# A change to a kernel

A Trainium2 kernel in raw Bass. Each change is traced through the code before it is run; then its result is given, and at the end why.

## The inputs

From the reference program:

~~~python
kernel_name = 'mk_cond_resid_d4_seqx_r8_0c6b38'
~~~

The reference program's inputs, by name, type and shape:

~~~text
x: float32 [32, 32, 256]
itok_B_0_7: int32 [32]
fside_8xS_0: float32 [8, 32]
itok_B_1_198: int32 [32]
itok_Bx257_0_4111: int32 [32, 257]
itok_B_37_3939: int32 [32]
itok_B_0_6: int32 [32]
L0_cond_weights: float32 [8, 32, 32]
L1_cond_weights: float32 [200, 32, 32]
L2_cond_Wq: float32 [256, 256]
L2_cond_Wk: float32 [128, 256]
L2_cond_Wv: float32 [128, 256]
L2_cond_Wo: float32 [256, 256]
L2_cond_q_norm_scale: float32 [32]
L2_cond_k_norm_scale: float32 [32]
L2_cond_k_blocks: float32 [4112, 4, 16, 32]
L2_cond_v_blocks: float32 [4112, 4, 16, 32]
L3_cond_W: float32 [256, 256]
L3_cond_A: float32 [8, 16, 256]
L3_cond_Bm: float32 [8, 256, 16]
L3_cond_scalings: float32 [8]
~~~

## The kernel

This version passes the check below. Parts that the changes do not touch are left out, as marked.

~~~python
import concourse.bass as bass
from concourse import mybir
from contextlib import ExitStack
import numpy as np
B, T, D = 32, 32, 256
TOK = B * T
NT = TOK // 128
BT = 128 // T
S0, S1 = 8, 200
H, G, HD = 8, 4, 32
BLK, WIN, NBLK = 16, 128, 257
NPOOL = 16 * NBLK
NSLOT = (WIN - 1 + T + BLK - 2) // BLK + 1
NKEY = NSLOT * BLK
HK = NKEY // 2
BR = 128 // NSLOT
RT = (B + BR - 1) // BR
RP = [min(BR, B - j * BR) * NSLOT for j in range(RT)]
NR = B * NSLOT
NA, RANK = 8, 16
SCALE = 256.0 ** -0.5
EPS = 1e-6
BIG = float(2.0 ** 100)
MAGIC = 1.5 * 2.0 ** 23
TWO_PI_HI = 6.28125
TWO_PI_LO = float(2 * np.pi - 6.28125)
PI_SAFE = 3.1415925
COLS_A = [("batch_in_tile", BT), ("channel", 1), ("read_batch", RT * B), ("slot", RT), ("read_row", RT),
          ("write_batch", B), ("half", 1), ("write_row", 1), ("offset", 8), ("code", 1), ("adapter", 1),
          ("index", 1), ("group_parity", 2), ("inv_freq", 16), ("half_sign", 32), ("subject", 2), ("same_channel", 32), ("other_parity", 2)]
COLS_B = [("ident", 128), ("iota", 128), ("later", 128), ("distance", NKEY), ("same_token", 128)]
def columns(table):
    at, out = 0, {}
    for name, n in table:
        out[name] = (at, at + n)
        at += n
    return out, at
AT_A, WA = columns(COLS_A)
AT_B, WB = columns(COLS_B)
# ... lines 40 to 42 left out
    v["batch_in_tile"] = (p[:, None] // T == np.arange(BT)[None]).astype(np.float32)
# ... lines 44 to 72 left out
def build(nc, x, index_rows, fside, table, w0, w1, wqkvT_in, woT_in, norm_scales, kblocks, vblocks, w3T_in,
          aT_in, bT_in, scaling_rows, const_a, const_b, out):
    f32, bf16, i32 = mybir.dt.float32, mybir.dt.bfloat16, mybir.dt.int32
    ALU, ACT, AX = mybir.AluOpType, mybir.ActivationFunctionType, mybir.AxisListType
# ... lines 77 to 82 left out
    ctx = ExitStack()
    with ctx:
        def sb(name, shape, dt=f32):
            return ctx.enter_context(nc.sbuf_tensor(name, shape, dt))
        def sem(name):
            return ctx.enter_context(nc.semaphore(name))
        ca = sb("ca", [128, WA])
        cb = sb("cb", [128, WB])
        def A_(name):
            return ca[:, AT_A[name][0]:AT_A[name][1]]
        def B_(name):
            return cb[:, AT_B[name][0]:AT_B[name][1]]
        ident = B_("ident")
        spread = sb("spread", [128, BT, 128], bf16)
        vec_i = sb("vec_i", [128, 4, B], i32)
        vec = sb("vec", [128, 4, B])
        tokv = sb("tokv", [128, 4, NT])
        idx1f = sb("idx1f", [128, NT])
        idx1 = sb("idx1", [128, NT], i32)
        rkv = sb("rkv", [128, 4, RT])
# ... lines 103 to 116 left out
        bias = sb("bias", [128, NT])
# ... lines 118 to 120 left out
        nscale = sb("nscale", [128, 2, HD])
# ... lines 122 to 124 left out
        dist = sb("dist", [128, 2, NKEY])
        maskb = sb("maskb", [128, NT, NKEY], bf16)
# ... lines 127 to 134 left out
        early = kz[:, :, :].rearrange("p j n -> p (j n)")
# ... lines 136 to 151 left out
        OH = sb("OH", [128, BLK, NR])
        KT = sb("KT", [128, B, NKEY])
        VT = sb("VT", [128, B, NKEY])
# ... lines 155 to 159 left out
        def squares(n, count):
            return (sq_a, sq_b)[n // (NT // 2)][:, n % (NT // 2):n % (NT // 2) + count, :]
# ... lines 162 to 167 left out
        pick4 = eq[:, 512:640].rearrange("p (v n b) -> p v n b", v=4, b=BT)
        pick0 = vflat[:, 3584:5632].rearrange("p (k n) -> p k n", k=2)
        turn = vflat[:, 3840:4352].rearrange("p (k n i) -> p k n i", k=2, n=2 * NT)
        red = vflat[:, 4352:4864].rearrange("p (k n i) -> p k n i", k=2, n=2 * NT)
        ang = vflat[:, 4864:5120].rearrange("p (n i) -> p n i", n=2 * NT)
        vz, kzc = kz, vraw
        NQB = 4
        QB = early[:, 0:NQB * 1024].rearrange("p (k b g q) -> p k b g q", k=NQB, b=BT, g=2)
        kflat = kraw[:, :, :].rearrange("p j n -> p (j n)")
        def carve(at, n):
            return kflat[:, at:at + n], at + n
        P_, at = carve(0, 3 * 2 * NKEY)
        P = P_.rearrange("p (k g c) -> p k g c", k=3, g=2)
        PT_, at = carve(at, 2 * 512)
        PT = PT_.rearrange("p (k n) -> p k n", k=2)
        V2_, at = carve(at, 4 * 256)
        V2 = V2_.rearrange("p (k n) -> p k n", k=4)
        QT_, at = carve(at, B * 2 * T)
        QT = QT_.rearrange("p (b q) -> p b q", b=B)
        woT_, at = carve(at, 2 * D)
        woT = woT_.rearrange("p (h o) -> p h o", h=2)
        x3T_, at = carve(at, 256)
        x3T = x3T_.rearrange("p (c t) -> p c t", c=2)
        xam, at = carve(at, 128)
        oT = sb("oT", [128, 2, 128])
        nmax = sb("nmax", [128, B, 2])
        rsum = sb("rsum", [128, B, 2])
        rinv = sb("rinv", [128, B, 2])
        bank = [ctx.enter_context(nc.psum_tensor(f"bank{i}", [128, 512], f32)) for i in range(8)]
        s_vec = sem("s_vec")
        s_ca = sem("s_ca")
        s_cb = sem("s_cb")
        s_x = [sem("s_x0"), sem("s_x1")]
        s_w0 = sem("s_w0")
        s_small = sem("s_small")
# ... lines 203 to 229 left out
        v_max = sem("v_max")
        v_v2 = sem("v_v2")
        v_norm = sem("v_norm")
# ... lines 233 to 237 left out
        v_live = sem("v_live")
        a_oh = sem("a_oh")
        p_hit = sem("p_hit")
        s_wo = sem("s_wo")
        g_zk = sem("g_zk")
        g_zv = sem("g_zv")
        g_qb = sem("g_qb")
        a_ot = sem("a_ot")
        a_x3t = sem("a_x3t")
        a_same = sem("a_same")
        a_trig = sem("a_trig")
        a_wrow = sem("a_wrow")
        a_xt = sem("a_xt")
# ... lines 251 to 254 left out
        a_qt = sem("a_qt")
        a_t1 = sem("a_t1")
        a_exp = sem("a_exp")
        a_pt = sem("a_pt")
# ... lines 259 to 266 left out
        p_t1 = sem("p_t1")
        p_s = sem("p_s")
        p_v2 = sem("p_v2")
        p_pt = sem("p_pt")
        p_o = sem("p_o")
# ... lines 272 to 275 left out
        PICK_BANK = [0, 1]
        L0_BANK = [3, 4]
        L1_BANK = [5, 6]
        XT_BANK = [7, 2]
        Z_BANK = [4, 5, 6]
        QT_BANK = [0, 1]
        T1_BANK = [2, 3, 7, 4, 5, 6]
        S_BANK = [0, 1, 2]
        PT_BANK = [3, 4]
        V2_BANK, O_BANK, TAIL_BANK = 5, 6, 7
        NT1 = 2 * BLK
        HITS = {0: range(0, 4), 1: range(4, 8), 2: range(8, 12), 3: range(12, 16)}
        def t1_dst(k):
            return (VT if k < BLK else KT)[:, :, NSLOT * (k % BLK):NSLOT * (k % BLK) + NSLOT]
        def t1_src(k):
            return bank[T1_BANK[k % 6]][:, 0:NR].rearrange("p (b s) -> p b s", b=B)
        OH_DVE = 12
        def clear_args(dst, raw, j):
            r = RP[j]
            return (dst[0:r, j, :].rearrange("p (o g d) -> p g o d", g=G, o=BLK),
                    raw[0:r, j, :].rearrange("p (g o d) -> p g o d", g=G, o=BLK),
                    keep[0:r, j, :].unsqueeze(1).unsqueeze(3).broadcast_to([r, G, BLK, HD]))
        block = ctx.enter_context(nc.Block())
        @block.sync
        def _(sp):
            sp.dma_start(vec_i[:, :, :], index_rows.partition_broadcast(128)).then_inc(s_vec, 16)
            sp.dma_start(ca[:, :], const_a).then_inc(s_ca, 16)
            sp.dma_start(w0_sb[:, :, :], w0.rearrange("(k s) c d -> (s c) k d", k=2)).then_inc(s_w0, 16)
            sp.dma_start(fside_sb[:, :, :], fside.rearrange("s (a d) -> s a d", a=1).broadcast_to([S0, BT, HD]))\
                .then_inc(s_w0, 16)
            sp.dma_start(xs[:, 0:4, :], x_rows[:, 0:4, :]).then_inc(s_x[0], 16)
            sp.dma_start(xs[:, 4:8, :], x_rows[:, 4:8, :]).then_inc(s_x[1], 16)
            sp.dma_start(cb[:, :], const_b).then_inc(s_cb, 16)
            sp.dma_start(wqkvT[:, :, :], wqkvT_in).then_inc(s_wqkv, 16)
            sp.dma_start(nscale[:, :, :], norm_scales.partition_broadcast(128)).then_inc(s_small, 16)
            sp.dma_start(scal[:, :], scaling_rows).then_inc(s_small, 16)
            sp.dma_start(w3T[:, :, :], w3T_in).then_inc(s_w3, 16)
            sp.dma_start(abT[:, 0:256].rearrange("p (c n) -> p c n", c=2), aT_in).then_inc(s_w3, 16)
            sp.dma_start(abT[:, 256:512], bT_in).then_inc(s_w3, 16)
            sp.wait_ge(g_zk, RT)
            sp.dma_start(woT[:, :, :], woT_in).then_inc(s_wo, 16)
            for n in range(NT):
                sp.wait_ge(v_fin, n + 1)
                sp.dma_start(out_rows[:, n, :], xs[:, n, :]).then_inc(s_out, 16)
            sp.wait_ge(s_out, 16 * NT)
        @block.gpsimd
        def _(pool):
            pool.memset(eps[:, :], HD * EPS).then_inc(g_ones, 1)
            pool.memset(ones_b[:, :], 1.0).then_inc(g_ones, 1)
            def gather(dst, src, idx, done):
                pool.indirect_dma_start(out=dst, out_offset=None, in_=src,
                                        in_offset=bass.IndirectOffsetOnAxis(ap=idx, axis=0)).then_inc(done, 16)
            pool.wait_ge(v_idx1, 1)
            for n in range(NT):
                gather(wg[:, n, :], w1_rows, idx1[:, n:n + 1], s_g1)
            pool.wait_ge(v_idxt, 1)
            for j in range(RT):
                gather(rblk_i[0:RP[j], j:j + 1], table_rows, ridx[0:RP[j], j:j + 1], s_rt)
            for j in range(2):
                gather(wtab_i[:, j:j + 1], table_rows, widx[:, j:j + 1], s_wt)
            pool.wait_ge(s_rt, 16 * RT)
            for j in range(RT):
                gather(kraw[0:RP[j], j, :], k_rows, rblk_i[0:RP[j], j:j + 1], s_k)
            for j in range(RT):
                gather(vraw[0:RP[j], j, :], v_rows, rblk_i[0:RP[j], j:j + 1], s_v)
            pool.wait_ge(v_keep, 1)
            for raw, dst, landed, done in ((vraw, vz, s_v, g_zv), (kraw, kzc, s_k, g_zk)):
                pool.wait_ge(landed, 16 * RT)
                if dst is kzc:
                    pool.wait_ge(g_zv, RT)
                for j in range(RT):
                    pool.tensor_tensor(*clear_args(dst, raw, j), ALU.mult).then_inc(done, 1)
            pool.wait_ge(p_t1, BLK)
            pool.wait_ge(a_qt, NT)
            for n in range(NT):
                if n >= NQB:
                    pool.wait_ge(p_s, BT * (n - NQB + 1))
                for g in range(G):
                    src = QT[:, BT * n:BT * n + BT, :]
                    pool.tensor_tensor(QB[:, n % NQB, :, g // 2, 64 * (g % 2):64 * (g % 2) + 64], src,
                                       A_("batch_in_tile")[:, g:g + 1].unsqueeze(2).broadcast_to([128, BT, 2 * T]),
                                       ALU.mult).then_inc(g_qb, 1)
        @block.scalar
        def _(act):
            act.wait_ge(s_ca, 16)
            act.wait_ge(s_cb, 16)
            for b in range(BT):
                nc.scalar.activation(spread[:, b, :], B_("same_token"), ACT.Copy,
                                     scale=A_("batch_in_tile")[:, b:b + 1]).then_inc(a_same, 1)
            act.wait_ge(p_idx, 1)
            for h in range(2):
                nc.scalar.activation(wrow[:, 512 * h:512 * h + 512], bank[h][:, :], ACT.Copy).then_inc(a_wrow, 1)
            nc.scalar.activation(rrow, bank[3][:, 0:NR], ACT.Copy).then_inc(a_wrow, 1)
            for n in range(NT):
                act.wait_ge(p_xt, n + 1)
                nc.scalar.activation(xT[:, :, 128 * n:128 * n + 128],
                                     bank[XT_BANK[n % 2]][:, 0:256].rearrange("p (c t) -> p c t", c=2),
                                     ACT.Copy).then_inc(a_xt, 1)
                nc.scalar.activation(xTo[:, :, :, BT * n:BT * n + BT, :].rearrange("p c o b i -> p c o (b i)"),
                                     bank[XT_BANK[n % 2]][:, 256:512].rearrange("p (c o e) -> p c o e", c=2, o=BLK),
                                     ACT.Copy).then_inc(a_xt, 1)
            act.wait_ge(v_live, 1)
            for o in range(OH_DVE, BLK):
                nc.scalar.activation(OH[:, o, :], rrow, ACT.Square, bias=wlive16[:, o:o + 1], scale=-1.0)\
                    .then_inc(a_oh, 1)
            for o in range(OH_DVE, BLK):
                act.wait_ge(a_oh, o - OH_DVE + 1)
                nc.scalar.activation(OH[:, o, :], OH[:, o, :], ACT.Relu, bias=1.0, scale=-1.0).then_inc(a_oh, 1)
            act.wait_ge(v_angles, 1)
            nc.scalar.activation(trig[:, :, :, :], red[:, :, :, :], ACT.Sin).then_inc(a_trig, 1)
            def queries_out(n):
                act.wait_ge(p_qt, n + 1)
                src = bank[QT_BANK[n % 2]][:, 0:256].rearrange("p (h b t) -> p b h t", h=2, b=BT)
                dst = QT[:, BT * n:BT * n + BT, :].rearrange("p b (h t) -> p b h t", h=2)
                nc.scalar.activation(dst, src, ACT.Copy).then_inc(a_qt, 1)
            def root(m):
                act.wait_ge(v_sums, m + 1)
                nc.scalar.activation(ss[:, 1, 2 * m:2 * m + 2, :], ss[:, 0, 2 * m:2 * m + 2, :], ACT.Sqrt,
                                     bias=eps[:, 0:1]).then_inc(a_root, 1)
            act.wait_ge(g_ones, 2)
            for n in range(NT):
                if n >= 4 and n % 2 == 0:
                    root(n // 2 - 2)
                act.wait_ge(p_z, n + 1)
                z = bank[Z_BANK[n % 3]]
                nc.scalar.activation(squares(n, 1), z[:, 0:384].unsqueeze(1), ACT.Square).then_inc(a_sq, 1)
                nc.scalar.activation(qr[:, n, :], z[:, 0:256], ACT.Copy).then_inc(a_z, 1)
                nc.scalar.activation(new[:, n, :, :], z[:, 256:512].rearrange("p (k q) -> p k q", k=2), ACT.Copy)\
                    .then_inc(a_z, 1)
            root(NT // 2 - 2)
            for k in range(NT1):
                if k == 3:
                    root(NT // 2 - 1)
                if k == BLK:
                    act.wait_ge(g_zk, RT)
                    act.wait_ge(v_sums, NT // 2)
                if k >= BLK and k % 2 == 0:
                    queries_out((k - BLK) // 2)
                act.wait_ge(p_t1, k + 1)
                nc.scalar.activation(t1_dst(k), t1_src(k), ACT.Copy).then_inc(a_t1, 1)
                if k >= BLK and k % 2 == 0:
                    n = (k - BLK) // 2
                    act.wait_ge(v_mid, 1)
                    if n >= 2:
                        act.wait_ge(v_dist, n - 1)
                    nc.scalar.activation(dist[:, n % 2, :], B_("distance"), ACT.Square, bias=tok[:, 5, n:n + 1])\
                        .then_inc(a_dist, 1)
            def pt_out(b):
                act.wait_ge(p_pt, b + 1)
                if b >= 2:
                    act.wait_ge(p_o, b - 1)
                nc.scalar.activation(PT[0:HK, b % 2, :], bank[PT_BANK[b % 2]][0:HK, :], ACT.Copy).then_inc(a_pt, 1)
            def heads_out(n):
                act.wait_ge(p_o, BT * n + BT)
                if n >= 1:
                    act.wait_ge(p_y, n)
                nc.scalar.activation(oT[:, :, :].rearrange("p h (b t) -> p b h t", b=BT),
                                     bank[O_BANK][:, 0:256].rearrange("p (b h t) -> p b h t", b=BT, h=2),
                                     ACT.Copy).then_inc(a_ot, 1)
            def x3_out(n):
                act.wait_ge(p_x3t, n + 1)
                nc.scalar.activation(x3T[:, :, :], bank[TAIL_BANK][:, 0:256].rearrange("p (c t) -> p c t", c=2),
                                     ACT.Copy).then_inc(a_x3t, 1)
            for i in range(B + 6):
                if i < B:
                    act.wait_ge(v_max, i + 1)
                    if i >= 3:
                        act.wait_ge(p_pt, i - 2)
                    for g in range(2):
                        nc.scalar.activation(P[:, i % 3, g, :], bank[S_BANK[i % 3]][:, NKEY * g:NKEY * g + NKEY],
                                             ACT.Exp, bias=nmax[:, i, g:g + 1], scale=SCALE,
                                             accum_out=rsum[:, i, g:g + 1]).then_inc(a_exp, 1)
                if 2 <= i < B + 2:
                    pt_out(i - 2)
                if i >= 6 and (i - 6) % BT == 0:
                    heads_out((i - 6) // BT)
                if i >= 8 and (i - 8) % BT == 0:
                    x3_out((i - 8) // BT)
        @block.vector
        def _(dve):
            V = nc.vector
            chain = [0]
            def link(ins):
                chain[0] += 1
                ins.then_inc(v_chain, 1)
                dve.wait_ge(v_chain, chain[0])
            def blocks_of(dst, src):
                link(V.tensor_scalar(dst, src, (1.0 - BLK) / 2, 1.0 / BLK, ALU.add, ALU.mult))
                link(V.tensor_scalar(dst, dst, MAGIC, None, ALU.add))
                link(V.tensor_scalar(dst, dst, MAGIC, None, ALU.subtract))
# ... lines 466 to 469 left out
                                 A_("batch_in_tile").unsqueeze(1).unsqueeze(1).broadcast_to([128, 4, NT, BT]),
# ... lines 471 to 477 left out
            for h in range(2):
                b = slice(B // 2 * h, B // 2 * h + B // 2)
                V.tensor_tensor(pick0[:, :, 512 * h:512 * h + 512].rearrange("p k (b c) -> p k b c", c=32),
                                subj[:, :, b].unsqueeze(3).broadcast_to([128, 2, B // 2, 32]),
                                A_("same_channel").unsqueeze(1).unsqueeze(1).broadcast_to([128, 2, B // 2, 32]),
                                ALU.mult).then_inc(v_pick0, 1)
            V.tensor_scalar(hot[:, :], vec[0:S0, 0, :], A_("index")[0:S0, :], None, ALU.is_equal).then_inc(v_hot, 1)
            link(V.tensor_tensor(rtmp[:, :, :], A_("read_batch").rearrange("p (j b) -> p j b", j=RT),
                                 vec[:, 2, :].unsqueeze(1).broadcast_to([128, RT, B]), ALU.mult))
# ... lines 487 to 499 left out
            def block_diagonal(m, h, src):
                n = slice(4 * h, 4 * h + 4)
                V.tensor_tensor(bd[:, m, n, :].rearrange("p n (b d) -> p n b d", b=BT),
                                src.unsqueeze(2).broadcast_to([128, 4, BT, 32]),
                                A_("batch_in_tile").unsqueeze(1).unsqueeze(3).broadcast_to([128, 4, BT, 32]),
                                ALU.mult).then_inc(v_bd, 1)
            def picked_weights(h):
                dve.wait_ge(p_pick, h + 1)
                block_diagonal(0, h, bank[PICK_BANK[h]][:, 0:128].rearrange("p (n d) -> p n d", n=4))
# ... lines 509 to 516 left out
                                 A_("batch_in_tile").unsqueeze(1).broadcast_to([128, NT, BT]), ALU.mult))
# ... lines 518 to 523 left out
            def add_mix0(g):
                dve.wait_ge(p_l0, g + 1)
                for n in (2 * g, 2 * g + 1):
                    V.scalar_tensor_tensor(xs[:, n, :], bank[L0_BANK[g % 2]][:, 256 * (n % 2):256 * (n % 2) + 256],
                                           bias[:, n:n + 1], xs[:, n, :], ALU.add, ALU.add).then_inc(v_x1, 1)
            def add_mix1(g):
                dve.wait_ge(p_l1, g + 1)
                V.tensor_tensor(xs[:, 2 * g:2 * g + 2, :],
                                bank[L1_BANK[g % 2]][:, :].rearrange("p (n d) -> p n d", n=2),
                                xs[:, 2 * g:2 * g + 2, :], ALU.add).then_inc(v_x2, 1)
# ... lines 534 to 589 left out
                            -1.0, 1.0, ALU.mult, ALU.add)
            V.tensor_scalar(keep[0:RP[2], 2, :], bank[0][0:RP[2], 2 * BLK:3 * BLK], -1.0, 1.0, ALU.mult, ALU.add)\
                .then_inc(v_keep, 1)
            dve.wait_ge(v_keep, 1)
            dve.wait_ge(s_small, 32)
            dve.wait_ge(a_trig, 1)
            link(V.tensor_scalar(nscale[:, :, :], nscale[:, :, :], 1.0, float(HD) ** 0.5, ALU.add, ALU.mult))
            link(V.tensor_tensor(nsign[:, :, :], nscale[:, :, :],
                                 A_("half_sign").unsqueeze(1).broadcast_to([128, 2, HD]), ALU.mult))
            for k in range(2):
                t = slice(NT * k, NT * k + NT)
                for f, (dst, sc) in enumerate(((rope_s, nsign), (rope_c, nscale))):
                    last = V.tensor_tensor(
# ... lines 603 to 607 left out
            def sum_squares(m):
                dve.wait_ge(a_sq, 2 * m + 2)
                V.tensor_reduce(ss[:, 0, 2 * m:2 * m + 2, :], squares(2 * m, 2).rearrange("p n (h d) -> p n h d", h=12),
                                AX.X, ALU.add).then_inc(v_sums, 1)
            sum_squares(0)
            for m in range(NT // 2):
# ... lines 614 to 642 left out
            link(V.tensor_scalar(tok[:, 1, :], tokv[:, 2, :], float(1 - WIN), 0.0, ALU.add, ALU.max))
            blocks_of(tok[:, 3, :], tok[:, 1, :])
            link(V.scalar_tensor_tensor(tok[:, 4, :], tok[:, 3, :], float(BLK), tokv[:, 2, :], ALU.mult, ALU.subtract))
            V.tensor_scalar(tok[:, 5, :], tok[:, 4, :], WIN / 2 - 0.5, None, ALU.add).then_inc(v_mid, 1)
            for n in range(NT):
                dve.wait_ge(a_dist, n + 1)
                V.tensor_scalar(maskb[:, n, :], dist[:, n % 2, :], (WIN / 2) ** 2, -BIG, ALU.is_gt, ALU.mult)\
                    .then_inc(v_dist, 1)
            V.tensor_scalar(amask[:, :], vec[:, 3, :], A_("adapter"), scal[:, 0:1], ALU.is_equal, ALU.mult)\
                .then_inc(v_mask, 1)
            tail = bank[TAIL_BANK]
            def normalise(b):
                dve.wait_ge(a_exp, 2 * (b + 1))
                link(V.reciprocal(rinv[:, b, :], rsum[:, b, :]))
                for g in range(2):
                    V.tensor_scalar(P[:, b % 3, g, :], P[:, b % 3, g, :], rinv[:, b, g:g + 1], None, ALU.mult)\
                        .then_inc(v_norm, 1)
            def add_attention(n):
                dve.wait_ge(p_y, n + 1)
                V.tensor_tensor(xs[:, n, :], tail[:, 0:256], xs[:, n, :], ALU.add).then_inc(v_x3, 1)
            def pick_adapter(n):
                dve.wait_ge(p_xa, n + 1)
                V.tensor_tensor(xam[:, :].rearrange("p (b t) -> p b t", b=BT),
                                tail[:, 256:384].rearrange("p (b t) -> p b t", b=BT),
                                amask[:, BT * n:BT * n + BT].unsqueeze(2).broadcast_to([128, BT, T]),
                                ALU.mult).then_inc(v_xam, 1)
            def add_last(n):
                dve.wait_ge(p_h, n + 1)
                V.tensor_tensor(xs[:, n, :], tail[:, 0:256], xs[:, n, :], ALU.add).then_inc(v_fin, 1)
            for i in range(B + 7):
                if i < B:
                    dve.wait_ge(p_s, i + 1)
                    link(V.tensor_reduce(nmax[:, i, :], bank[S_BANK[i % 3]][:, 0:2 * NKEY]
                                         .rearrange("p (g c) -> p g c", g=2), AX.X, ALU.max))
                    V.tensor_scalar(nmax[:, i, :], nmax[:, i, :], -SCALE, None, ALU.mult).then_inc(v_max, 1)
                if 1 <= i < B + 1:
                    normalise(i - 1)
                if i < B and i % 2 == 0:
                    dve.wait_ge(p_v2, i // 2 + 1)
                    if i >= 4:
                        dve.wait_ge(p_o, i - 2)
                    V.tensor_copy(V2[0:HK, i % 4:i % 4 + 2, :],
                                  bank[V2_BANK][0:HK, :].rearrange("p (b n) -> p b n", b=2)).then_inc(v_v2, 1)
                n, r = (i - 7) // BT, (i - 7) % BT
                if n >= 0:
                    if r == 0:
                        add_attention(n)
                    if r == 2:
                        pick_adapter(n)
                    if r == 3:
                        add_last(n)
        @block.tensor
        def _(pe):
            M = nc.tensor.matmul
            X = nc.tensor.transpose
            def half(w, c, h):
                return w[:, h, 128 * c:128 * c + 128]
            pe.wait_ge(s_w0, 32)
            for h in range(2):
                pe.wait_ge(v_pick0, h + 1)
                for n in range(4):
                    for k in range(2):
                        last = M(bank[PICK_BANK[h]][:, 32 * n:32 * n + 32],
                                 pick0[:, k, 512 * h + 128 * n:512 * h + 128 * n + 128], w0_sb[:, k, :],
                                 start=(k == 0), stop=(k == 1))
                last.then_inc(p_pick, 1)
            pe.wait_ge(v_hot, 1)
            M(bank[2][:, 0:B], fside_sb[:, :, :].rearrange("s a d -> s (a d)"), hot[:, :], start=True, stop=True)\
                .then_inc(p_bias, 1)
            def spread_block_numbers():
                pe.wait_ge(s_cb, 16)
                pe.wait_ge(v_blk, 2)
                for j in range(8):
                    X(bank[j // 4][:, 128 * (j % 4):128 * (j % 4) + 128], wblk[:, j:j + 1].broadcast_to([128, 128]), ident)
                for j in range(RT):
                    last = X(bank[3][:, BR * NSLOT * j:BR * NSLOT * j + RP[j]],
                             rblk[0:RP[j], j:j + 1].broadcast_to([RP[j], 128]), ident[0:RP[j], 0:RP[j]])
                last.then_inc(p_idx, 1)
            for m, (banks, done, added) in enumerate(((L0_BANK, p_l0, v_x1), (L1_BANK, p_l1, v_x2))):
                for g in range(4):
# ... lines 723 to 750 left out
            def queries(n):
                pe.wait_ge(v_rope, 2 * (n // 2) + 1)
                if n >= 2:
                    pe.wait_ge(a_qt, n - 1)
                for h in range(2):
                    last = X(bank[QT_BANK[n % 2]][:, 128 * h:128 * h + 128],
                             qr[:, n, 128 * h:128 * h + 128], ident)
                last.then_inc(p_qt, 1)
            pe.wait_ge(s_wqkv, 16)
            pe.wait_ge(a_xt, 2 * NT)
            for n in range(NT):
# ... lines 762 to 777 left out
                for c in range(2):
                    last = M(z[:, 256:512], xTo[:, c, 2 * n:2 * n + 2, :, :].rearrange("p o b i -> p (o b i)"),
                             wqkvT[:, c, 256:512], start=(c == 0), stop=(c == 1))
                last.then_inc(p_z, 1)
            for k in range(NT1):
                kind, o = k // BLK, k % BLK
# ... lines 784 to 797 left out
                    M(z[:, BR * NSLOT * j:BR * NSLOT * j + RP[j]],
                      clean[0:RP[j], j, 128 * o:128 * o + 128], ident[0:RP[j], 0:RP[j]],
                      start=(j == 0), stop=False, is_transpose=True, skip_group_check=True)
                M(z[:, 0:NR], new[:, o // 2, 1 - kind, :], OH[:, o, :], start=False, stop=True,
                  skip_group_check=True).then_inc(p_t1, 1)
            tail = bank[TAIL_BANK]
            def scores(b):
                if b >= 3:
                    pe.wait_ge(a_exp, 2 * (b - 2))
                n = b // BT
                if b % BT == 0:
                    pe.wait_ge(g_qb, G * (n + 1))
                z = bank[S_BANK[b % 3]][:, 0:2 * NKEY].rearrange("p (g c) -> p g c", g=2)
                M(z, spread[:, b % BT, :], maskb[:, n, :].unsqueeze(1).broadcast_to([128, 2, NKEY]),
                  start=True, stop=False)
                for g in range(2):
                    last = M(z[:, g, :], QB[:, n % NQB, b % BT, g, :], KT[:, b, :], start=False, stop=(g == 1))
                last.then_inc(p_s, 1)
            def values(b):
                if b >= 2:
                    pe.wait_ge(v_v2, b // 2)
                for q in range(4):
                    last = X(bank[V2_BANK][0:HK, 128 * q:128 * q + 128],
                             VT[:, b + q // 2, HK * (q % 2):HK * (q % 2) + HK], ident)
                last.then_inc(p_v2, 1)
            def turn_probs(b):
                pe.wait_ge(v_norm, 2 * (b + 1))
                if b >= 2:
                    pe.wait_ge(a_pt, b - 1)
                for g in range(2):
                    for c in range(2):
                        q = 2 * g + c
                        last = X(bank[PT_BANK[b % 2]][0:HK, 128 * q:128 * q + 128],
                                 P[:, b % 3, g, HK * c:HK * c + HK], ident)
                last.then_inc(p_pt, 1)
            def weigh(b):
                pe.wait_ge(a_pt, b + 1)
                pe.wait_ge(v_v2, b // 2 + 1)
                if b % BT == 0 and b >= BT:
                    pe.wait_ge(a_ot, b // BT)
                for c in range(2):
                    for g in range(G):
                        last = M(bank[O_BANK][32 * g:32 * g + 32, 64 * (b % BT):64 * (b % BT) + 64],
                                 V2[0:HK, b % 4, 128 * c + 32 * g:128 * c + 32 * g + 32],
                                 PT[0:HK, b % 2, 128 * (2 * (g // 2) + c) + 64 * (g % 2):
                                    128 * (2 * (g // 2) + c) + 64 * (g % 2) + 64],
                                 start=(c == 0), stop=(c == 1))
                last.then_inc(p_o, 1)
            def project(n):
                pe.wait_ge(a_ot, n + 1)
                if n >= 1:
                    pe.wait_ge(v_fin, n)
                for h in range(2):
                    last = M(tail[:, 0:256], oT[:, h, :], woT[:, h, :], start=(h == 0), stop=(h == 1))
                last.then_inc(p_y, 1)
            def turn_x3(n):
                pe.wait_ge(v_x3, n + 1)
                for c in range(2):
                    last = X(tail[:, 128 * c:128 * c + 128], half(xs, c, n), ident)
                last.then_inc(p_x3t, 1)
            def adapter_in(n):
                pe.wait_ge(a_x3t, n + 1)
                for c in range(2):
                    last = M(tail[:, 256:384], abT[:, 128 * c:128 * c + 128], x3T[:, c, :],
                             start=(c == 0), stop=(c == 1))
                last.then_inc(p_xa, 1)
            def adapter_out(n):
                pe.wait_ge(v_xam, n + 1)
                for c in range(2):
                    M(tail[:, 0:256], x3T[:, c, :], w3T[:, c, :], start=(c == 0), stop=False)
                M(tail[:, 0:256], xam[:, :], abT[:, 256:512], start=False, stop=True).then_inc(p_h, 1)
            pe.wait_ge(v_mask, 1)
            pe.wait_ge(a_same, BT)
            pe.wait_ge(a_t1, NT1)
            pe.wait_ge(a_qt, NT)
            pe.wait_ge(s_w3, 48)
            pe.wait_ge(s_wo, 16)
            for i in range(B + 7):
                n, r = (i - 7) // BT, (i - 7) % BT
                if i < B:
                    scores(i)
                    if i % 2 == 0:
                        values(i)
                if n >= 0 and r == 2:
                    adapter_in(n)
                if n >= 0 and r == 3:
                    adapter_out(n)
                if 2 <= i < B + 2:
                    turn_probs(i - 2)
                if n >= 0 and r == 0:
                    project(n)
                if n >= 0 and r == 1:
                    turn_x3(n)
                if 3 <= i < B + 3:
                    weigh(i - 3)
def kernel(**inputs):
    import numpy as _np
    import concourse.bacc as _bacc
    from concourse import mybir as _mybir
    from concourse.bass_utils import run_bass_kernel_spmd as _run
    nc = _bacc.Bacc("TRN2", target_bir_lowering=False, num_devices=1)
    arrays, args = {}, []
    def give(name, a):
        a = _np.ascontiguousarray(a)
        name = "in_" + name
        arrays[name] = a
        args.append(nc.dram_tensor(name, a.shape, _mybir.dt.from_np(a.dtype), kind="ExternalInput").ap())
    def rows(w):
        return w.T.reshape(2, 128, w.shape[0]).transpose(1, 0, 2)
    i = inputs
    give("x", i["x"])
    give("index_rows", _np.stack([i["itok_B_0_7"], i["itok_B_1_198"], i["itok_B_37_3939"], i["itok_B_0_6"]]))
    give("fside", i["fside_8xS_0"])
    give("block_table", i["itok_Bx257_0_4111"])
    give("mix0_weights", i["L0_cond_weights"])
    give("mix1_weights", i["L1_cond_weights"])
    give("wqkvT", rows(_np.concatenate([i["L2_cond_Wq"], i["L2_cond_Wk"], i["L2_cond_Wv"]], 0)))
    give("woT", i["L2_cond_Wo"].reshape(D, G, 2, HD).transpose(1, 3, 2, 0).reshape(128, 2, D))
    give("norm_scales", _np.stack([i["L2_cond_q_norm_scale"], i["L2_cond_k_norm_scale"]]))
    give("k_blocks", i["L2_cond_k_blocks"])
    give("v_blocks", i["L2_cond_v_blocks"])
    give("w3T", rows(i["L3_cond_W"]))
    give("aT", rows(i["L3_cond_A"].reshape(NA * RANK, D)))
    give("bT", i["L3_cond_Bm"].transpose(0, 2, 1).reshape(NA * RANK, D))
    give("scaling_rows", _np.repeat(i["L3_cond_scalings"], RANK)[:, None])
    for name, a in zip(("const_a", "const_b"), constants()):
        give(name, a)
    args.append(nc.dram_tensor("out_0_dram", (B, T, D), _mybir.dt.float32, kind="ExternalOutput").ap())
    build(nc, *args)
    r = _run(nc, [arrays], core_ids=[0])
    return r.results[0]["out_0_dram"]
~~~

## The check

Each version is built for the chip and then run in the instruction-level simulator with its race detector on. The run must end, and the outputs must be finite and agree with the reference within bounds. A version can fail by a data race, a semaphore race, a deadlock, NaN or inf, wrong values, a read of memory that it has not written, or a refusal by the build. The simulator fills memory that was never written with NaN and refuses most reads of bytes that still belong to an earlier tile. The race detector takes semaphore waits and drains, with what follows from them, as order. Queue order serves between TensorE's matmuls and transposes, except in the row-tile case below; on another engine it does not order a compute instruction's write after an earlier compute instruction's read, whatever the distance. It also counts as data races, when nothing orders them, two engines on one PSUM bank and 32-partition quadrant, reads included; two matmuls from different row tiles of one tiling mode into one bank and quadrant; and two Pool instructions in which different Q7 cores both read or both write the same 16 partitions, the cores being counted from each operand's start partition. A wait on an engine's compute instruction covers its earlier compute instructions. Most reads of SBUF or PSUM bytes last written under another tensor's name are refused, padding included.

## Change 1, to the kernel above

~~~diff
--- before.py
+++ after.py
@@ -4,6 +4,7 @@
 import numpy as np
 B, T, D = 32, 32, 256
 TOK = B * T
+NP = B // 2
 NT = TOK // 128
 BT = 128 // T
 S0, S1 = 8, 200
@@ -93,7 +94,7 @@
         def B_(name):
             return cb[:, AT_B[name][0]:AT_B[name][1]]
         ident = B_("ident")
-        spread = sb("spread", [128, BT, 128], bf16)
+        spread = sb("spread", [128, 2, 128], bf16)
         vec_i = sb("vec_i", [128, 4, B], i32)
         vec = sb("vec", [128, 4, B])
         tokv = sb("tokv", [128, 4, NT])
@@ -171,29 +172,29 @@
         red = vflat[:, 4352:4864].rearrange("p (k n i) -> p k n i", k=2, n=2 * NT)
         ang = vflat[:, 4864:5120].rearrange("p (n i) -> p n i", n=2 * NT)
         vz, kzc = kz, vraw
-        NQB = 4
-        QB = early[:, 0:NQB * 1024].rearrange("p (k b g q) -> p k b g q", k=NQB, b=BT, g=2)
         kflat = kraw[:, :, :].rearrange("p j n -> p (j n)")
-        def carve(at, n):
-            return kflat[:, at:at + n], at + n
-        P_, at = carve(0, 3 * 2 * NKEY)
-        P = P_.rearrange("p (k g c) -> p k g c", k=3, g=2)
-        PT_, at = carve(at, 2 * 512)
-        PT = PT_.rearrange("p (k n) -> p k n", k=2)
-        V2_, at = carve(at, 4 * 256)
+        def carve(region, at, n):
+            return region[:, at:at + n], at + n
+        P_, at = carve(early, 0, 2 * G * NKEY)
+        P = P_.rearrange("p (k g c) -> p k g c", k=2, g=G)
+        PT_, at = carve(early, at, 4 * 512)
+        PT = PT_.rearrange("p (k n) -> p k n", k=4)
+        V2_, at = carve(kflat, 0, 4 * 256)
         V2 = V2_.rearrange("p (k n) -> p k n", k=4)
-        QT_, at = carve(at, B * 2 * T)
+        QT_, at = carve(kflat, at, B * 2 * T)
         QT = QT_.rearrange("p (b q) -> p b q", b=B)
-        woT_, at = carve(at, 2 * D)
+        woT_, at = carve(kflat, at, 2 * D)
         woT = woT_.rearrange("p (h o) -> p h o", h=2)
-        x3T_, at = carve(at, 256)
+        x3T_, at = carve(kflat, at, 256)
         x3T = x3T_.rearrange("p (c t) -> p c t", c=2)
-        xam, at = carve(at, 128)
+        xam, at = carve(kflat, at, 128)
         oT = sb("oT", [128, 2, 128])
-        nmax = sb("nmax", [128, B, 2])
-        rsum = sb("rsum", [128, B, 2])
-        rinv = sb("rinv", [128, B, 2])
-        bank = [ctx.enter_context(nc.psum_tensor(f"bank{i}", [128, 512], f32)) for i in range(8)]
+        nmax = sb("nmax", [128, NP, G])
+        rsum = sb("rsum", [128, NP, G])
+        rinv = sb("rinv", [128, NP, G])
+        score_banks = ctx.enter_context(nc.psum_tensor("score_banks", [128, G, 512], f32))
+        bank = [score_banks[:, g, :] for g in range(G)]
+        bank += [ctx.enter_context(nc.psum_tensor(f"bank{i}", [128, 512], f32))[:, :] for i in range(G, 8)]
         s_vec = sem("s_vec")
         s_ca = sem("s_ca")
         s_cb = sem("s_cb")
@@ -241,7 +242,6 @@
         s_wo = sem("s_wo")
         g_zk = sem("g_zk")
         g_zv = sem("g_zv")
-        g_qb = sem("g_qb")
         a_ot = sem("a_ot")
         a_x3t = sem("a_x3t")
         a_same = sem("a_same")
@@ -280,9 +280,10 @@
         Z_BANK = [4, 5, 6]
         QT_BANK = [0, 1]
         T1_BANK = [2, 3, 7, 4, 5, 6]
-        S_BANK = [0, 1, 2]
-        PT_BANK = [3, 4]
-        V2_BANK, O_BANK, TAIL_BANK = 5, 6, 7
+        TURN_BANK = [4, 5]
+        O_BANK, TAIL_BANK = 6, 7
+        def turn_bank(p, k):
+            return bank[TURN_BANK[(3 * p + k) % 2]]
         NT1 = 2 * BLK
         HITS = {0: range(0, 4), 1: range(4, 8), 2: range(8, 12), 3: range(12, 16)}
         def t1_dst(k):
@@ -345,23 +346,13 @@
                     pool.wait_ge(g_zv, RT)
                 for j in range(RT):
                     pool.tensor_tensor(*clear_args(dst, raw, j), ALU.mult).then_inc(done, 1)
-            pool.wait_ge(p_t1, BLK)
-            pool.wait_ge(a_qt, NT)
-            for n in range(NT):
-                if n >= NQB:
-                    pool.wait_ge(p_s, BT * (n - NQB + 1))
-                for g in range(G):
-                    src = QT[:, BT * n:BT * n + BT, :]
-                    pool.tensor_tensor(QB[:, n % NQB, :, g // 2, 64 * (g % 2):64 * (g % 2) + 64], src,
-                                       A_("batch_in_tile")[:, g:g + 1].unsqueeze(2).broadcast_to([128, BT, 2 * T]),
-                                       ALU.mult).then_inc(g_qb, 1)
         @block.scalar
         def _(act):
             act.wait_ge(s_ca, 16)
             act.wait_ge(s_cb, 16)
             for b in range(BT):
-                nc.scalar.activation(spread[:, b, :], B_("same_token"), ACT.Copy,
-                                     scale=A_("batch_in_tile")[:, b:b + 1]).then_inc(a_same, 1)
+                nc.scalar.activation(spread[:, b // 2, 64 * (b % 2):64 * (b % 2) + 64], B_("same_token")[:, 0:64],
+                                     ACT.Copy, scale=A_("batch_in_tile")[:, b:b + 1]).then_inc(a_same, 1)
             act.wait_ge(p_idx, 1)
             for h in range(2):
                 nc.scalar.activation(wrow[:, 512 * h:512 * h + 512], bank[h][:, :], ACT.Copy).then_inc(a_wrow, 1)
@@ -420,13 +411,22 @@
                         act.wait_ge(v_dist, n - 1)
                     nc.scalar.activation(dist[:, n % 2, :], B_("distance"), ACT.Square, bias=tok[:, 5, n:n + 1])\
                         .then_inc(a_dist, 1)
-            def pt_out(b):
-                act.wait_ge(p_pt, b + 1)
-                if b >= 2:
-                    act.wait_ge(p_o, b - 1)
-                nc.scalar.activation(PT[0:HK, b % 2, :], bank[PT_BANK[b % 2]][0:HK, :], ACT.Copy).then_inc(a_pt, 1)
+            def exponents(p):
+                act.wait_ge(v_max, p + 1)
+                if p >= 2:
+                    act.wait_ge(p_pt, 2 * (p - 1))
+                for g in range(G):
+                    nc.scalar.activation(P[:, p % 2, g, :], bank[g][:, 0:NKEY], ACT.Exp, bias=nmax[:, p, g:g + 1],
+                                         scale=-1.0, accum_out=rsum[:, p, g:g + 1]).then_inc(a_exp, 1)
+            def pt_out(p):
+                for k in range(2):
+                    act.wait_ge(p_pt, 2 * p + k + 1)
+                    if p >= 2:
+                        act.wait_ge(p_o, p - 1)
+                    nc.scalar.activation(PT[0:HK, 2 * (p % 2) + k, :], turn_bank(p + 1, k + 1)[0:HK, :], ACT.Copy)\
+                        .then_inc(a_pt, 1)
             def heads_out(n):
-                act.wait_ge(p_o, BT * n + BT)
+                act.wait_ge(p_o, 2 * n + 2)
                 if n >= 1:
                     act.wait_ge(p_y, n)
                 nc.scalar.activation(oT[:, :, :].rearrange("p h (b t) -> p b h t", b=BT),
@@ -436,21 +436,15 @@
                 act.wait_ge(p_x3t, n + 1)
                 nc.scalar.activation(x3T[:, :, :], bank[TAIL_BANK][:, 0:256].rearrange("p (c t) -> p c t", c=2),
                                      ACT.Copy).then_inc(a_x3t, 1)
-            for i in range(B + 6):
-                if i < B:
-                    act.wait_ge(v_max, i + 1)
-                    if i >= 3:
-                        act.wait_ge(p_pt, i - 2)
-                    for g in range(2):
-                        nc.scalar.activation(P[:, i % 3, g, :], bank[S_BANK[i % 3]][:, NKEY * g:NKEY * g + NKEY],
-                                             ACT.Exp, bias=nmax[:, i, g:g + 1], scale=SCALE,
-                                             accum_out=rsum[:, i, g:g + 1]).then_inc(a_exp, 1)
-                if 2 <= i < B + 2:
-                    pt_out(i - 2)
-                if i >= 6 and (i - 6) % BT == 0:
-                    heads_out((i - 6) // BT)
-                if i >= 8 and (i - 8) % BT == 0:
-                    x3_out((i - 8) // BT)
+            for i in range(NP + 3):
+                if i < NP:
+                    exponents(i)
+                if 1 <= i < NP + 1:
+                    pt_out(i - 1)
+                if i >= 3 and i % 2 == 1:
+                    heads_out((i - 3) // 2)
+                if i >= 4 and i % 2 == 0:
+                    x3_out((i - 4) // 2)
         @block.vector
         def _(dve):
             V = nc.vector
@@ -593,7 +587,10 @@
             dve.wait_ge(v_keep, 1)
             dve.wait_ge(s_small, 32)
             dve.wait_ge(a_trig, 1)
-            link(V.tensor_scalar(nscale[:, :, :], nscale[:, :, :], 1.0, float(HD) ** 0.5, ALU.add, ALU.mult))
+            for k, factor in enumerate((-SCALE, 1.0)):
+                scaled = V.tensor_scalar(nscale[:, k, :], nscale[:, k, :], 1.0, factor * float(HD) ** 0.5,
+                                         ALU.add, ALU.mult)
+            link(scaled)
             link(V.tensor_tensor(nsign[:, :, :], nscale[:, :, :],
                                  A_("half_sign").unsqueeze(1).broadcast_to([128, 2, HD]), ALU.mult))
             for k in range(2):
@@ -646,17 +643,26 @@
             V.tensor_scalar(tok[:, 5, :], tok[:, 4, :], WIN / 2 - 0.5, None, ALU.add).then_inc(v_mid, 1)
             for n in range(NT):
                 dve.wait_ge(a_dist, n + 1)
-                V.tensor_scalar(maskb[:, n, :], dist[:, n % 2, :], (WIN / 2) ** 2, -BIG, ALU.is_gt, ALU.mult)\
+                V.tensor_scalar(maskb[:, n, :], dist[:, n % 2, :], (WIN / 2) ** 2, BIG, ALU.is_gt, ALU.mult)\
                     .then_inc(v_dist, 1)
             V.tensor_scalar(amask[:, :], vec[:, 3, :], A_("adapter"), scal[:, 0:1], ALU.is_equal, ALU.mult)\
                 .then_inc(v_mask, 1)
             tail = bank[TAIL_BANK]
-            def normalise(b):
-                dve.wait_ge(a_exp, 2 * (b + 1))
-                link(V.reciprocal(rinv[:, b, :], rsum[:, b, :]))
-                for g in range(2):
-                    V.tensor_scalar(P[:, b % 3, g, :], P[:, b % 3, g, :], rinv[:, b, g:g + 1], None, ALU.mult)\
+            def normalise(p):
+                dve.wait_ge(a_exp, G * (p + 1))
+                link(V.reciprocal(rinv[:, p, :], rsum[:, p, :]))
+                for g in range(G):
+                    V.tensor_scalar(P[:, p % 2, g, :], P[:, p % 2, g, :], rinv[:, p, g:g + 1], None, ALU.mult)\
                         .then_inc(v_norm, 1)
+            def maxima(p):
+                dve.wait_ge(p_s, p + 1)
+                V.tensor_reduce(nmax[:, p, :], score_banks[:, :, 0:NKEY], AX.X, ALU.min).then_inc(v_max, 1)
+            def values_out(p):
+                dve.wait_ge(p_v2, p + 1)
+                if p >= 2:
+                    dve.wait_ge(p_o, p - 1)
+                V.tensor_copy(V2[0:HK, 2 * (p % 2):2 * (p % 2) + 2, :],
+                              turn_bank(p, 0)[0:HK, :].rearrange("p (b n) -> p b n", b=2)).then_inc(v_v2, 1)
             def add_attention(n):
                 dve.wait_ge(p_y, n + 1)
                 V.tensor_tensor(xs[:, n, :], tail[:, 0:256], xs[:, n, :], ALU.add).then_inc(v_x3, 1)
@@ -669,28 +675,18 @@
             def add_last(n):
                 dve.wait_ge(p_h, n + 1)
                 V.tensor_tensor(xs[:, n, :], tail[:, 0:256], xs[:, n, :], ALU.add).then_inc(v_fin, 1)
-            for i in range(B + 7):
-                if i < B:
-                    dve.wait_ge(p_s, i + 1)
-                    link(V.tensor_reduce(nmax[:, i, :], bank[S_BANK[i % 3]][:, 0:2 * NKEY]
-                                         .rearrange("p (g c) -> p g c", g=2), AX.X, ALU.max))
-                    V.tensor_scalar(nmax[:, i, :], nmax[:, i, :], -SCALE, None, ALU.mult).then_inc(v_max, 1)
-                if 1 <= i < B + 1:
+            for i in range(NP + 5):
+                if i >= 6 and i % 2 == 0:
+                    add_last((i - 6) // 2)
+                if 1 <= i < NP + 1:
                     normalise(i - 1)
-                if i < B and i % 2 == 0:
-                    dve.wait_ge(p_v2, i // 2 + 1)
-                    if i >= 4:
-                        dve.wait_ge(p_o, i - 2)
-                    V.tensor_copy(V2[0:HK, i % 4:i % 4 + 2, :],
-                                  bank[V2_BANK][0:HK, :].rearrange("p (b n) -> p b n", b=2)).then_inc(v_v2, 1)
-                n, r = (i - 7) // BT, (i - 7) % BT
-                if n >= 0:
-                    if r == 0:
-                        add_attention(n)
-                    if r == 2:
-                        pick_adapter(n)
-                    if r == 3:
-                        add_last(n)
+                if i < NP:
+                    maxima(i)
+                    values_out(i)
+                if i >= 4 and i % 2 == 0 and i < NP + 4:
+                    add_attention((i - 4) // 2)
+                if i >= 5 and i % 2 == 1:
+                    pick_adapter((i - 5) // 2)
         @block.tensor
         def _(pe):
             M = nc.tensor.matmul
@@ -801,47 +797,51 @@
                 M(z[:, 0:NR], new[:, o // 2, 1 - kind, :], OH[:, o, :], start=False, stop=True,
                   skip_group_check=True).then_inc(p_t1, 1)
             tail = bank[TAIL_BANK]
-            def scores(b):
-                if b >= 3:
-                    pe.wait_ge(a_exp, 2 * (b - 2))
-                n = b // BT
-                if b % BT == 0:
-                    pe.wait_ge(g_qb, G * (n + 1))
-                z = bank[S_BANK[b % 3]][:, 0:2 * NKEY].rearrange("p (g c) -> p g c", g=2)
-                M(z, spread[:, b % BT, :], maskb[:, n, :].unsqueeze(1).broadcast_to([128, 2, NKEY]),
-                  start=True, stop=False)
-                for g in range(2):
-                    last = M(z[:, g, :], QB[:, n % NQB, b % BT, g, :], KT[:, b, :], start=False, stop=(g == 1))
+            def scores(p):
+                if p >= 1:
+                    pe.wait_ge(a_exp, G * p)
+                n = p // 2
+                for g in range(G):
+                    M(bank[g][:, 0:NKEY], spread[:, p % 2, :], maskb[:, n, :], start=True, stop=False,
+                      skip_group_check=True)
+                for g in range(G):
+                    for k in range(2):
+                        last = M(bank[g][64 * k:64 * k + 64, 0:NKEY], QT[HD * g:HD * g + HD, 2 * p + k, :],
+                                 KT[HD * g:HD * g + HD, 2 * p + k, :], start=False, stop=True, skip_group_check=True,
+                                 tile_position=(HD * g, 64 * k))
                 last.then_inc(p_s, 1)
-            def values(b):
-                if b >= 2:
-                    pe.wait_ge(v_v2, b // 2)
+            def values(p):
+                if p >= 2:
+                    pe.wait_ge(a_pt, 2 * (p - 2) + 1)
                 for q in range(4):
-                    last = X(bank[V2_BANK][0:HK, 128 * q:128 * q + 128],
-                             VT[:, b + q // 2, HK * (q % 2):HK * (q % 2) + HK], ident)
+                    last = X(turn_bank(p, 0)[0:HK, 128 * q:128 * q + 128],
+                             VT[:, 2 * p + q // 2, HK * (q % 2):HK * (q % 2) + HK], ident)
                 last.then_inc(p_v2, 1)
-            def turn_probs(b):
-                pe.wait_ge(v_norm, 2 * (b + 1))
-                if b >= 2:
-                    pe.wait_ge(a_pt, b - 1)
-                for g in range(2):
+            def turn_probs(p):
+                for k in range(2):
+                    pe.wait_ge(v_norm, G * p + 2 * k + 2)
+                    if k == 0 and p >= 1:
+                        pe.wait_ge(a_pt, 2 * (p - 1) + 2)
+                    if k == 1 and p + 1 < NP:
+                        pe.wait_ge(v_v2, p + 2)
+                    for q in range(4):
+                        last = X(turn_bank(p + 1, k + 1)[0:HK, 128 * q:128 * q + 128],
+                                 P[:, p % 2, 2 * k + q // 2, HK * (q % 2):HK * (q % 2) + HK], ident)
+                    last.then_inc(p_pt, 1)
+            def weigh(p):
+                pe.wait_ge(a_pt, 2 * p + 2)
+                pe.wait_ge(v_v2, p + 1)
+                if p % 2 == 0 and p >= 2:
+                    pe.wait_ge(a_ot, p // 2)
+                for k in range(2):
                     for c in range(2):
-                        q = 2 * g + c
-                        last = X(bank[PT_BANK[b % 2]][0:HK, 128 * q:128 * q + 128],
-                                 P[:, b % 3, g, HK * c:HK * c + HK], ident)
-                last.then_inc(p_pt, 1)
-            def weigh(b):
-                pe.wait_ge(a_pt, b + 1)
-                pe.wait_ge(v_v2, b // 2 + 1)
-                if b % BT == 0 and b >= BT:
-                    pe.wait_ge(a_ot, b // BT)
-                for c in range(2):
-                    for g in range(G):
-                        last = M(bank[O_BANK][32 * g:32 * g + 32, 64 * (b % BT):64 * (b % BT) + 64],
-                                 V2[0:HK, b % 4, 128 * c + 32 * g:128 * c + 32 * g + 32],
-                                 PT[0:HK, b % 2, 128 * (2 * (g // 2) + c) + 64 * (g % 2):
-                                    128 * (2 * (g // 2) + c) + 64 * (g % 2) + 64],
-                                 start=(c == 0), stop=(c == 1))
+                        for g in range(G):
+                            b = 2 * (p % 2) + k
+                            last = M(bank[O_BANK][HD * g:HD * g + HD, 64 * b:64 * b + 64],
+                                     V2[0:HK, b, 128 * c + HD * g:128 * c + HD * g + HD],
+                                     PT[0:HK, 2 * (p % 2) + g // 2, 256 * (g % 2) + 128 * c + 64 * k:
+                                        256 * (g % 2) + 128 * c + 64 * k + 64],
+                                     start=(c == 0), stop=(c == 1))
                 last.then_inc(p_o, 1)
             def project(n):
                 pe.wait_ge(a_ot, n + 1)
@@ -872,24 +872,19 @@
             pe.wait_ge(a_qt, NT)
             pe.wait_ge(s_w3, 48)
             pe.wait_ge(s_wo, 16)
-            for i in range(B + 7):
-                n, r = (i - 7) // BT, (i - 7) % BT
-                if i < B:
+            for i in range(NP + 4):
+                n = (i - 4) // 2
+                if i < NP:
                     scores(i)
-                    if i % 2 == 0:
-                        values(i)
-                if n >= 0 and r == 2:
-                    adapter_in(n)
-                if n >= 0 and r == 3:
-                    adapter_out(n)
-                if 2 <= i < B + 2:
-                    turn_probs(i - 2)
-                if n >= 0 and r == 0:
-                    project(n)
-                if n >= 0 and r == 1:
-                    turn_x3(n)
-                if 3 <= i < B + 3:
-                    weigh(i - 3)
+                    values(i)
+                if n >= 0:
+                    (project, adapter_in)[i % 2](n)
+                if 1 <= i < NP + 1:
+                    turn_probs(i - 1)
+                if 2 <= i < NP + 2:
+                    weigh(i - 2)
+                if n >= 0:
+                    (turn_x3, adapter_out)[i % 2](n)
 def kernel(**inputs):
     import numpy as _np
     import concourse.bacc as _bacc
~~~

### Trace

1. The diff in its order.
 - NP = 16 pairs; `spread` becomes [128, 2, 128].
 - QB, `g_qb` and the Pool loop go. P and PT move to `early` (kz); V2, QT, woT, x3T, xam are recarved in kraw.
 - nmax/rsum/rinv become [128, 16, 4]; banks 0-3 become one tensor `score_banks`.
 - Turn banks 4, 5 are shared by V and P transposes; O is 6, tail 7.
 - ACT: spread halves, `exponents`, `pt_out`, new loop. DVE: sign and SCALE folded into nscale, mask +BIG, `maxima`, `values_out`, new loop.
 - PE: `scores` with row tiles, `values`, `turn_probs`, `weigh`, new loop of NP + 4 trips.

2. Sizes. NSLOT = 173//16 + 1 = 11, NKEY = 176, HK = 88, RT = 3. `early` takes 2*4*176 + 4*512 = 3456 floats, inside the 4096 that QB and its view spanned. kflat takes 1024 + 2048 + 512 + 256 + 128 = 3968, less than the old carve (1056 + 1024 + 1024 + 2048 + ...). Both fit.

3. Are kz bytes still being read when P is written? The exponents follow `v_max`, which follows `p_s`, and PE issues scores only after `pe.wait_ge(a_t1, NT1)`, so all uses of clean blocks are over. QT in kraw is written after `act.wait_ge(g_zk, RT)`; woT after the same count on SP. The removed Pool waits guarded only QB. Names stay kz and kraw throughout.

4. Signs. q carries -SCALE, so s = -score plus BIG where masked. `maxima` takes the min, which is -max(score); `exponents` forms exp(-s + min s) = exp(score - max). The mask gives exp(-2^100) = 0. The first of the two nscale writes has no increment, but `link(scaled)` on the second covers it. The arithmetic holds.

5. Score matmuls. `spread[:, p % 2, 64*k...]` gets b = 2*(p%2) + k, matching batch 2p + k. The start=True mask clears and sets all four quadrants of bank g; the tiles add onto it. In bank g the only 32-row tile of the score matmuls is row 32g, with column tiles 0 and 64, so no two row tiles of that mode share a bank. Operand starts 32g and output starts 64k match `tile_position=(HD * g, 64 * k)`, which agrees with the Trainium skill's TensorE page: row from the SBUF start, column from the PSUM start. That part is legal by the printed lines.

6. Score bank reuse. `scores(p)` waits `a_exp` for G*p, so all exponents of p-1 have read, and they themselves followed `v_max`. DVE and ACT are not in one bank together. One DVE read spanning banks 0-3 is allowed; the skill's errata page says TRN2 can read multiple PSUM banks in one instruction.

7. Turn banks. values(p) has index 3p; turn_probs(p, k) has 3(p+1) + k + 1 = 3p+4+k. In PE order: V0=0, V1=3, T(0,0)=4, T(0,1)=5, V2=6, T(1,0)=7, T(1,1)=8, V3=9.
 - T(0,0) reuses bank 4 after V0: it waits `v_norm` 2, and normalise(0) follows values_out(0) on DVE, so it is covered.
 - T(0,1) in bank 5 follows V1: `v_v2` 2 covers it.
 - V2 follows T(0,0): `a_pt` 1.
 - T(1,1) in bank 4 follows V2: `v_v2` 3.
 - T(15,1), index 50, follows T(14,0), index 46: `a_pt` 30 covers it.
 No overwrite in these banks is unordered.

8. Do these waits let every trip advance? PE trip 0: scores(0), values(0). Trip 1: scores(1) waits `a_exp` 4; values(1); turn_probs(0). Its k=1 half needs `v_v2` 2. DVE trip 1 runs normalise(0), maxima(1), values_out(1), the last without a `p_o` wait since p < 2. So `v_v2` reaches 2 and `p_pt` reaches 2.

9. PE trip 2: scores(2) waits `a_exp` 8, which exponents(1) delivers. values(2) waits `a_pt` 1: ACT trip 1 runs exponents(1), then pt_out(0), so it arrives, and `p_v2` becomes 3. Then comes turn_probs(1), since the loop writes
 `if 1 <= i < NP + 1: turn_probs(i - 1)` before
 `if 2 <= i < NP + 2: weigh(i - 2)`.
 Its k=0 half needs `v_norm` 4 + 2 = 6 and `a_pt` 2. DVE trip 2 runs normalise(1) first, giving `v_norm` 8, and pt_out(0) gives `a_pt` 2. That half issues.

10. Its k=1 half: `if k == 1 and p + 1 < NP: pe.wait_ge(v_v2, p + 2)`, i.e. `v_v2` ≥ 3. The third increment comes from values_out(2). That call has `p_v2` 3, but then `if p >= 2: dve.wait_ge(p_o, p - 1)`, i.e. `p_o` ≥ 1.

11. Who raises `p_o`? Only `last.then_inc(p_o, 1)` in `weigh`. weigh(0) sits in PE trip 2, after turn_probs(1) on the same stream. PE stands at the `v_v2` wait, so weigh(0) is never issued; DVE stands at `p_o` 1, so `v_v2` stays at 2. Can `v_v2` get a third increment elsewhere? Its printed increment is only in `values_out`, and DVE trip 2 follows maxima(2), so the stuck call is the third. Can weigh(0) be earlier? i - 2 = 0 only at i = 2. The cycle is closed.

12. Does ACT offer a way out? ACT trip 2: exponents(2) waits `v_max` 3 (maxima(2) precedes values_out(2), so it arrives) and `p_pt` 2; then pt_out(1) takes `p_pt` 3 and waits at `p_pt` 4, which is T(1,1) itself. ACT increments neither `v_v2` nor `p_o`.

13. Remaining places. PT columns: 128q with q = 2*(g%2) + c equals 256*(g%2) + 128c, as `weigh` reads. O bank groups end (c=1) before the next k starts in the same quadrant. `add_last` precedes later use of the tail. None of these fails before trip 2.

14. Weighing. The arithmetic, layouts and bank ordering trace clean through trip 1. The cycle PE (`v_v2` ≥ 3 before weigh(0)) and DVE (`p_o` ≥ 1 before the third `v_v2`) holds on every schedule, as both streams are in program order at their waits. The run is forecast to stop at i = 2 with PE, DVE and then ACT waiting for ever. A build refusal of the new tiled matmul is the small remaining alternative.

Verdict before the run: it deadlocks (chance of passing: 3 in 100).

### Result

The version deadlocked.

~~~text
DeadlockException: Deadlock detected!
simulate(): machine quiescent with 21 timeline(s) still parked — deadlock:
  core 0 I-1588: parked on SemWait { wait: SyncWait { sync_type: semaphore, id: 135, ant_name: Some("v_v2"), wait_mode: sem_ge_imm, wait_value: Some(3), wait_reg: None }, receive_overhead_ns: 29 }
  core 0 I-2413: parked on SemWait { wait: SyncWait { sync_type: semaphore, id: 96, ant_name: Some("barrier_Pool_Activation_PE_DVE_SP_gather"), wait_mode: sem_ge_imm, wait_value: Some(4), wait_reg: None }, receive_overhead_ns: 8 }
  core 0 I-377: parked on SemWait { wait: SyncWait { sync_type: semaphore, id: 173, ant_name: Some("p_pt"), wait_mode: sem_ge_imm, wait_value: Some(4), wait_reg: None }, receive_overhead_ns: 8 }
  core 0 I-68: parked on SemWait { wait: SyncWait { sync_type: semaphore, id: 139, ant_name: Some("v_fin"), wait_mode: sem_ge_imm, wait_value: Some(1), wait_reg: None }, receive_overhead_ns: 0 }
  core 0 I-877: parked on SemWait { wait: SyncWait { sync_type: semaphore, id: 174, ant_name: Some("p_o"), wait_mode: sem_ge_imm, wait_value: Some(1), wait_reg: None }, receive_overhead_ns: 7 }
[cut]
~~~

## Trying a fix

Steps 10 and 11 found this fault: the parked `v_v2` 3 is PE's wait in `turn_probs(1)`, and `p_o` 1 is DVE's in `values_out(2)`. The parked `p_pt` 4 is step 12's. A repair must issue `weigh(i - 2)` before `turn_probs(i - 1)`.

~~~diff
--- before.py
+++ after.py
@@ -880,8 +880,8 @@
                 if n >= 0:
                     (project, adapter_in)[i % 2](n)
+                if 2 <= i < NP + 2:
+                    weigh(i - 2)
                 if 1 <= i < NP + 1:
                     turn_probs(i - 1)
-                if 2 <= i < NP + 2:
-                    weigh(i - 2)
                 if n >= 0:
                     (turn_x3, adapter_out)[i % 2](n)
~~~

In trip i, `weigh(i - 2)` needs `a_pt` 2(i - 2) + 2 and `v_v2` i - 1, both fed by trip i - 1. It gives `p_o` i - 1, so `values_out(i)` can run and release `turn_probs(i - 1)`. The `a_ot`, `v_fin` and tail waits also point backwards, and no buffer loses a wait. The main risk is a race or wrong values in the row-tiled scores, which the deadlock may have hidden. Chance of passing: 82 in 100.

The patched version passed the check.

The run confirms that the check passes once `weigh(i - 2)` precedes `turn_probs(i - 1)`; the patched version was not run on a chip. The feared race or wrong values in the row-tiled scores did not appear. The patch cures the fault: it keeps every wait and all of the change, and gives up only the issue of `turn_probs(i - 1)` ahead of `weigh(i - 2)` on PE. The printed lines show no second place to mend. The try's "must" is too strict: for a repair by call order, `weigh(i - 2)` need only precede the `k == 1` half of `turn_probs(i - 1)`, where the `v_v2` wait stands. Nor are both of its counts fed by trip i - 1: `v_v2` i - 1 comes from `values_out(i - 2)` in DVE's trip i - 2, one trip earlier.

## Why change 1 failed

A wait cannot be met when the increment it needs stands behind it on its own engine, even by way of another engine. The rule follows from each engine's program order.

Before the change `turn_probs` had its own `PT_BANK` and no wait on `v_v2`, so the same call order was harmless. A chip would hang too (not run): the Trainium skill's page on hangs names unsatisfiable waits as a usual cause.

The trace in hindsight. The forecast was right. Steps 9 to 11 decided it, by taking trip 2 in PE's printed order, and step 12 correctly found ACT without a way out.

Recounted: 4·1 + 0 + 2 = 6 for `v_norm` in step 9, and 3968 and 3456 floats for the carves in step 2 stand.

The build refusal left open in step 14 did not come: the version was built and ran until it deadlocked.

To carry over. When a change adds a wait or moves a call, list the waits of each stage and, for each trip on which a conditional wait first becomes active, check that the instruction that brings the semaphore to the awaited count does not stand later on the waiting engine's own stream, directly or through another engine.
